# Expert phase: token transposes for experts 1 to 7 moved from TensorE/PSUM to VectorE 32×32 blocks through an SBUF staging tile, with expert 0 peeled from the loop

A Trainium2 kernel in raw Bass, reviewed for correctness before it was run.

## The reference

~~~python
import numpy as np
import jax
import jax.numpy as jnp
def _softmax(x, axis=-1):
    return jax.nn.softmax(x, axis=axis)
def _gelu(x):
    return jax.nn.gelu(x, approximate=True)
def _silu(x):
    return jax.nn.silu(x)
def _sigmoid(x):
    return jax.nn.sigmoid(x)
def _layernorm(x, axis=-1, eps=1e-05):
    m = jnp.mean(x, axis=axis, keepdims=True)
    v = jnp.var(x, axis=axis, keepdims=True)
    return (x - m) / jnp.sqrt(v + eps)
def _scatter_add(tgt, idx, src, axis=0):
    return tgt.at[idx].add(src)
def _segment_sum(src, seg, n):
    return jax.ops.segment_sum(src, seg, n)
kernel_name = 'mk_prb_d1_jaxref_r4_5bc7a8'
def setup_inputs(seed: int=0):
    np.random.seed(seed)
    _w = jnp.asarray
    def _L0_attn_setup():
        import jax, jax.numpy as jnp
        import numpy as np
        D_MODEL = 256
        N_HEADS = 16
        D_HEAD = D_MODEL // N_HEADS
        WIN = 64
        NEG_INF = -1e+30
        def _band_mask(nb: int):
            ti = jnp.arange(WIN)[:, None]
            tj = jnp.arange(2 * WIN)[None, :]
            base = (tj >= ti + 1) & (tj <= ti + WIN)
            first = base & (tj >= WIN)
            rest = jnp.broadcast_to(base, (nb - 1, WIN, 2 * WIN))
            return jnp.concatenate([first[None], rest], axis=0)
        key = jax.random.key(seed)
        k1, k2, k3 = jax.random.split(key, 3)
        B, L = (4, 1024)
        x = jax.random.normal(k1, (B, L, D_MODEL), dtype=jnp.float32)
        w_qkv = jax.random.normal(k2, (D_MODEL, 3 * D_MODEL), dtype=jnp.float32) * (1.0 / np.sqrt(D_MODEL))
        w_out = jax.random.normal(k3, (D_MODEL, D_MODEL), dtype=jnp.float32) * (1.0 / np.sqrt(D_MODEL))
        return {'x': x, 'w_qkv': w_qkv, 'w_out': w_out}
    _L0_attn_in = _L0_attn_setup()
    def _L0_ffn_setup():
        import jax, jax.numpy as jnp
        import numpy as np
        E = 8
        K = 2
        CAP_FACTOR = 1.0
        key = jax.random.key(seed)
        k0, k1, k2, k3 = jax.random.split(key, 4)
        B, S, M, H = (4, 512, 256, 1024)
        x = jax.random.normal(k0, (B, S, M), jnp.float32)
        wg = jax.random.normal(k1, (M, E), jnp.float32) * 0.02
        w1 = jax.random.normal(k2, (E, M, H), jnp.float32) * 0.02
        b1 = jnp.zeros((E, H), jnp.float32)
        w2 = jax.random.normal(k3, (E, H, M), jnp.float32) * 0.02
        b2 = jnp.zeros((E, M), jnp.float32)
        return {'x': x, 'wg': wg, 'w1': w1, 'b1': b1, 'w2': w2, 'b2': b2}
    _L0_ffn_in = _L0_ffn_setup()
    _d = {'L0_attn_x': _L0_attn_in['x'], 'L0_attn_w_qkv': _L0_attn_in['w_qkv'], 'L0_attn_w_out': _L0_attn_in['w_out'], 'L0_ffn_wg': _L0_ffn_in['wg'], 'L0_ffn_w1': _L0_ffn_in['w1'], 'L0_ffn_b1': _L0_ffn_in['b1'], 'L0_ffn_w2': _L0_ffn_in['w2'], 'L0_ffn_b2': _L0_ffn_in['b2']}
    _x0 = _d['L0_attn_x']
    _d['L0_attn_x'] = jax.random.normal(jax.random.fold_in(jax.random.key(seed), 1), (4, 1024, 256), dtype=_x0.dtype)
    del _x0
    return _d
def reference(L0_attn_x, L0_attn_w_qkv, L0_attn_w_out, L0_ffn_wg, L0_ffn_w1, L0_ffn_b1, L0_ffn_w2, L0_ffn_b2):
    def _L0_attn_ref(x, w_qkv, w_out):
        import jax, jax.numpy as jnp
        import numpy as np
        D_MODEL = 256
        N_HEADS = 16
        D_HEAD = D_MODEL // N_HEADS
        WIN = 64
        NEG_INF = -1e+30
        def _band_mask(nb: int):
            ti = jnp.arange(WIN)[:, None]
            tj = jnp.arange(2 * WIN)[None, :]
            base = (tj >= ti + 1) & (tj <= ti + WIN)
            first = base & (tj >= WIN)
            rest = jnp.broadcast_to(base, (nb - 1, WIN, 2 * WIN))
            return jnp.concatenate([first[None], rest], axis=0)
        B, L, D = x.shape
        nb = L // WIN
        qkv = (x @ w_qkv).reshape(B, L, 3, N_HEADS, D_HEAD)
        q, k, v = (qkv[:, :, 0], qkv[:, :, 1], qkv[:, :, 2])
        def to_blocks(t):
            return t.transpose(0, 2, 1, 3).reshape(B, N_HEADS, nb, WIN, D_HEAD)
        qb, kb, vb = (to_blocks(q), to_blocks(k), to_blocks(v))
        zero_blk = jnp.zeros_like(kb[:, :, :1])
        k_kv = jnp.concatenate([jnp.concatenate([zero_blk, kb[:, :, :-1]], axis=2), kb], axis=3)
        v_kv = jnp.concatenate([jnp.concatenate([zero_blk, vb[:, :, :-1]], axis=2), vb], axis=3)
        scale = 1.0 / np.sqrt(D_HEAD)
        scores = jnp.einsum('bhnqd,bhnkd->bhnqk', qb, k_kv) * scale
        scores = jnp.where(_band_mask(nb), scores, NEG_INF)
        attn = jax.nn.softmax(scores, axis=-1)
        ob = jnp.einsum('bhnqk,bhnkd->bhnqd', attn, v_kv)
        out = ob.reshape(B, N_HEADS, L, D_HEAD).transpose(0, 2, 1, 3).reshape(B, L, D)
        return out @ w_out
    def _L0_ffn_ref(x, wg, w1, b1, w2, b2):
        import jax, jax.numpy as jnp
        import numpy as np
        E = 8
        K = 2
        CAP_FACTOR = 1.0
        B, S, M = x.shape
        N = B * S
        capacity = int(CAP_FACTOR * K * N // E)
        xt = x.reshape(N, M)
        logits = xt @ wg
        scores = jax.nn.softmax(logits, axis=-1)
        topv, topi = jax.lax.top_k(scores, K)
        topv = topv / jnp.sum(topv, axis=-1, keepdims=True)
        masks = jax.nn.one_hot(topi.T, E, dtype=jnp.int32)
        flat = masks.reshape(K * N, E)
        locs = jnp.cumsum(flat, axis=0) - 1
        pos = jnp.sum(locs * flat, axis=-1).reshape(K, N).T
        valid = pos < capacity
        gate = topv * valid.astype(topv.dtype)
        pos_c = jnp.where(valid, pos, 0)
        xk = xt[:, None, :] * valid[..., None].astype(xt.dtype)
        disp = jnp.zeros((E, capacity, M), xt.dtype)
        disp = disp.at[topi, pos_c].add(xk)
        h = jax.nn.relu(jnp.einsum('ecm,emh->ech', disp, w1) + b1[:, None, :])
        y = jnp.einsum('ech,ehm->ecm', h, w2) + b2[:, None, :]
        out = jnp.sum(gate[..., None] * y[topi, pos_c], axis=1)
        return out.reshape(B, S, M)
    x = L0_attn_x
    xn = _layernorm(x, axis=-1)
    x = x + _L0_attn_ref(xn, L0_attn_w_qkv, L0_attn_w_out) + _L0_ffn_ref(xn, L0_ffn_wg, L0_ffn_w1, L0_ffn_b1, L0_ffn_w2, L0_ffn_b2)
    return x
_drawn_inputs = setup_inputs
def setup_inputs(seed=0):
    import zlib
    import numpy as np
    out = dict(_drawn_inputs(seed))
    spreads = {'L0_ffn_b1': (0.0, 0.1), 'L0_ffn_b2': (0.0, 0.1)}
    factors = {}
    for name, (base, spread) in spreads.items():
        noise = np.random.default_rng([zlib.crc32(name.encode()), seed]).standard_normal(out[name].shape)
        drawn = base * np.exp(spread * noise) if base else spread * noise
        out[name] = jnp.asarray(drawn.astype(out[name].dtype))
    for name, factor in factors.items():
        out[name] = (out[name] * factor).astype(out[name].dtype)
    return out
~~~

## The kernel before

This version passed the check below.

Parts that the change does not touch are left out, as marked.

~~~python
import concourse.bass as bass
from concourse import mybir
from contextlib import ExitStack
fp32 = mybir.dt.float32
fp32r = mybir.dt.float32r
bf16 = mybir.dt.bfloat16
u32 = mybir.dt.uint32
i32 = mybir.dt.int32
ALU = mybir.AluOpType
ACT = mybir.ActivationFunctionType
AX = mybir.AxisListType
P = 128
B, L, D = 4, 1024, 256
N = B * L
KD = D // P
NT = N // P
E, K, H = 8, 2, 1024
CAP = K * N // E
HC = H // P
ST = CAP // P
HALF = CAP // 2
NH, DH, WIN = 16, 16, 64
VP = 3 * DH
VW = NH // 2 * VP
NB = L // WIN
NEG = -1e30
EPS = 1e-5
BIG = 3e38
class Mem:
    pass
def value_cols(rows):
    return rows.rearrange("p (h s d) -> p h s d", s=3, d=DH)[:, :, 0:3:2, :]
def pad_cols(tiles):
    return tiles[:, :, :].rearrange("p t (h s d) -> p t h s d", s=3, d=DH)[:, :, :, 1, :]
def alone(eng, sem, value):
    eng.wait_ge(sem, value)
    eng.sem_inc(Mem.passed, 1)
def split_products(pe, out, pairs, n_start=True, n_stop=True):
    last, n = None, 3 * len(pairs)
    i = 0
# ... lines 41 to 45 left out
def norm_phase(nc, m, x, xn_dram, wg, b1, w_qkv, w_out, w1):
    G, C = 4, 4
    TURNS = NT // (G * C)
    ctx = ExitStack()
    with ctx:
        sb = lambda n, s, d: ctx.enter_context(nc.sbuf_tensor(n, s, d))
        sem = lambda n: ctx.enter_context(nc.semaphore(n))
        ps = lambda n: ctx.enter_context(nc.psum_tensor(n, [P, 512], fp32))
# ... lines 54 to 62 left out
        WARM = 20
        PAIRS = TURNS * C // 2
        ROOTS_AT = (1, 3, 4)
        ON_DVE = [((0,), (0, 1))] * (PAIRS - 1) + [((0, 1, 2), (0, 1, 2))]
        ON_ACT = [((1, 2), (2,))] * (PAIRS - 1) + [((), (3,))]
        ON_POOL = [((3,), (3,))] * (PAIRS - 1) + [((3,), ())]
# ... lines 69 to 88 left out
        TD = KD * C
        def normalise(eng, n, tiles):
            i, c = n // C, n % C
            for j in tiles:
                eng.tensor_scalar(xnb[c][:, i * G + j, :], xin[c][:, i * G + j, :], mean[:, n, j:j + 1], rstd[:, n, j:j + 1],
                                  ALU.subtract, ALU.mult).then_inc(norm_done[c], 1)
        @block.sync
        def _(sp):
# ... lines 97 to 111 left out
        def _(pool):
            pool.memset(m.eye[:, :], 0.0).then_inc(made, 1)
            pool.wait_ge(made, 1)
            pool.affine_select(out=m.eye[:, :], in_=m.eye[:, :], compare_op=ALU.not_equal, fill=1.0,
# ... lines 116 to 189 left out
        def _(act):
# ... lines 191 to 209 left out
            def logits_out(i):
                act.wait_ge(lT_done, i + 2)
                act.activation(lT[:, :], psL[:, :], ACT.Copy).then_inc(lT_copied, 1)
            def logits_in(i):
                act.wait_ge(l_done, i + 1)
                act.activation(m.logits[:, i * C * G:(i + 1) * C * G, :].rearrange("p (c j) e -> p j c e", c=C),
                               psX[:, :].rearrange("p (j c r) -> p j c r", j=G, c=C)[:, :, :, 0:E],
                               ACT.Copy).then_inc(l_copied, 1)
            roots(0)
            for n in range(TURNS * C):
# ... lines 220 to 226 left out
                for k in range(KD):
                    act.wait_ge(t_done, (i + 1) * TD + c * KD + k + 1)
                    act.activation(xT[:, T_OF(n), k, :], psT[c % 2 * 2 + k][:, :], ACT.Copy).then_inc(xT_done, 1)
                if c == 1 and i:
                    logits_in(i - 1)
# ... lines 232 to 234 left out
        def _(pe):
# ... lines 236 to 242 left out
            for i in range(TURNS):
                for c in range(C):
                    pe.wait_ge(norm_done[c], G * (i + 1))
                    pe.wait_ge(xT_done, i * TD + KD * (c + 1))
                    for k in range(KD):
                        for j in range(G):
                            last = pe.transpose(psT[c % 2 * 2 + k][:, j * P:(j + 1) * P],
                                                xnb[c][:, i * G + j, k * P:(k + 1) * P], m.eye[:, :])
                        last.then_inc(t_done, 1)
                pe.wait_ge(xT_done, 4 + (i + 1) * TD)
                pe.wait_ge(lT_copied, i + 1)
                for k in range(KD):
                    for c in range(C):
                        last = pe.matmul(psL[32 * c:32 * c + E, :], wgs[:, k, :], xT[:, T_OF(i * C + c), k, :],
                                         start=(k == 0), stop=(k == KD - 1))
                last.then_inc(lT_done, 1)
                pe.wait_ge(lT_copied, i + 2)
                pe.wait_ge(l_copied, i + 1)
                for j in range(G):
                    last = pe.transpose(psX[:, j * P:(j + 1) * P], lT[:, j * P:(j + 1) * P], m.eye[:, :])
                last.then_inc(l_done, 1)
            pe.wait_ge(w_in, 16)
            pe.transpose(psB[:, 0:E * HC], raw_b1[:, :], m.eye[0:E * HC, 0:E * HC]).then_inc(b1_t, 1)
def route_phase(nc, m, xn_dram, w2, b2):
    C = K * NT
    ctx = ExitStack()
    with ctx:
        sb = lambda n, s, d: ctx.enter_context(nc.sbuf_tensor(n, s, d))
        sem = lambda n: ctx.enter_context(nc.semaphore(n))
        ps = lambda n: ctx.enter_context(nc.psum_tensor(n, [P, 512], fp32))
# ... lines 273 to 292 left out
        R = 16
# ... lines 294 to 297 left out
        BY_DVE, BY_POOL, BY_ACT = slice(0, 4), range(4, 7), range(7, R)
        tabp = sb("r_tabp", [P, E * ST], fp32)
        KEYS = KD * len(m.early_k)
        K_DVE = (5, 7)
        kst = sb("r_kst", [P, KEYS, L // 2], fp32)
        pre_ps, tot_ps, tab_ps = ps("r_pre"), ps("r_tot"), ps("r_tab")
        UT, UL = L // 2 // P, L // 2
# ... lines 305 to 321 left out
        CONSTS = 7
# ... lines 323 to 346 left out
        def _(pool):
            it = dict(allow_small_or_imprecise_dtypes=True)
            pool.iota(iota_e8[:, :], pattern=[[1, E]], base=-E, channel_multiplier=0, **it).then_inc(consts, 1)
            pool.iota(iota_p[:, :], pattern=[[1, 1]], base=0, channel_multiplier=1, **it).then_inc(consts, 1)
# ... lines 351 to 360 left out
            pool.memset(m.vs0[0:WIN, 0, :], 0.0)
            pool.memset(pad_cols(m.va0), 0.0).then_inc(pads, 1)
            for g in range(C // R):
                pool.wait_ge(hot_a, g + 1)
                if g >= 2:
                    pool.wait_ge(hot_used, g - 1)
                for r in BY_POOL:
                    ins = pool.tensor_scalar(ohV[:, g % 2, r, 0, :], ohA[:, g % 2, r, :], float((g * R + r) % NT), 0.0,
                                             ALU.mult, ALU.add)
                ins.then_inc(hot_tile, 1)
            pool.wait_ge(m.tokens, 1)
            for j in range(ST // 2):
                pool.indirect_dma_start(m.xg[j][:, :], None, xn_dram,
                                        bass.IndirectOffsetOnAxis(ap=m.token_of[:, j:j + 1], axis=0))\
                    .then_inc(m.xg_in[j], 16)
        @block.scalar
        def _(act):
            act.wait_ge(consts, 2)
            act.activation(warm[:, :], iota_p[:, :], ACT.Exp, scale=0.0)
            act.wait_ge(sh_done, 1)
            act.activation(ex[:, :, :], shifted[:, :, :], ACT.Exp).then_inc(ex_done, 1)
            def key_copy(n):
                act.wait_ge(k_done, n + 1)
                key_copied(act.activation(kst[:, n, :], psK[n % 3][:, :], ACT.Copy), n)
            key_copy(0)
            key_copy(1)
            for n in range(4):
                act.wait_ge(item_done, n + 1)
                if n % 2 == 0:
                    for s in range(2):
                        ins = act.activation(m.q0[:, n // 2, :, s, :],
                                             psA[n % 2][:, :].rearrange("p (n t) -> p n t", t=WIN),
                                             ACT.Copy, scale=m.parity[:, s:s + 1])
                else:
                    ins = act.activation(m.k0[:, n // 2, WIN:WIN + UL], psA[n % 2][:, :], ACT.Copy)
                ins.then_inc(item_free, 1)
                if n % 2:
                    key_copy(2 + n // 2)
            for g in range(C // R):
# ... lines 400 to 402 left out
                for r in BY_ACT:
                    act.activation(ohV[:, g % 2, r, 0, :], ohA[:, g % 2, r, :], ACT.Copy, scale=float((g * R + r) % NT))
                act.activation(ohV[:, g % 2, :, 1, :], ohA[:, g % 2, :, :], ACT.Copy, scale=iota_p[:, 0:1])\
                    .then_inc(hot_place, 1)
                act.wait_ge(item_done, 4 + g + 1)
                act.activation(value_cols(m.va0[:, g, :]),
                               psA[g % 2][:, 0:D].rearrange("p (h s d) -> p h s d", s=2, d=DH), ACT.Copy).then_inc(item_free, 1)
            for n in range(4, KEYS):
                if n not in K_DVE:
                    key_copy(n)
        @block.tensor
        def _(pe):
            def keys(n, terms=range(KD)):
                unit, j = m.early_k[n // KD], n % KD
                if n >= 3 and terms[0] == 0:
                    pe.wait_ge(k_copied[n % 3], n // 3)
                for k in terms:
# ... lines 420 to 428 left out
            pe.matmul(pre_ps[:, :], tri[:, :], flat, start=True, stop=True)
            pe.matmul(tot_ps[:, :], ones[:, :], flat, start=True, stop=True).then_inc(sums_done, 1)
            for n in range(4):
                if n >= 2:
# ... lines 433 to 447 left out
            for g in range(C // R):
# ... lines 449 to 452 left out
                for r in range(R):
                    last = pe.matmul(tab_ps[:, 0:2 * E * ST], ohB[:, g % 2, :, r],
                                     ohV[:, g % 2, r, :, :].rearrange("p a c -> p (a c)"), start=False, stop=False)
                last.then_inc(hot_used, 1)
                if g < KD:
                    keys(4, (g,))
            pe.matmul(tab_ps[:, 0:2 * E * ST], zeros[:, :], zeros[:, :], start=False, stop=True).then_inc(tab_done, 1)
            for n in range(5, KEYS):
                keys(n)
        @block.vector
        def _(dve):
# ... lines 464 to 507 left out
            for g in range(C // R):
                if g >= 2:
                    dve.wait_ge(hot_used, g - 1)
                dve.tensor_tensor(ohA[:, g % 2, :, :], iota_a[:, :].unsqueeze(1).broadcast_to([P, R, E * ST]),
                                  along(abf[:, 0, :], g, slice(0, R)), ALU.is_equal).then_inc(hot_a, 1)
                dve.wait_ge(hot_a, g + 1)
                dve.tensor_tensor(ohV[:, g % 2, BY_DVE, 0, :], ohA[:, g % 2, BY_DVE, :],
                                  along(iota_t[:, :, :].rearrange("p k t -> p (k t)"), g, BY_DVE), ALU.mult)
                dve.tensor_tensor(ohB[:, g % 2, :, :], iota_b[:, :, :], wide(abf[:, 1, :], g, P), ALU.is_equal).then_inc(hot_b, 1)
            link(dve.tensor_scalar(valid[:, :], pos[:, :], float(CAP), None, ALU.is_lt))
            dve.tensor_tensor(m.gates[:, :], topv[:, :, :].rearrange("p k t -> p (k t)"), valid[:, :], ALU.mult)
            link(dve.tensor_tensor(kept[:, :], pos[:, :], valid[:, :], ALU.mult))
            link(dve.scalar_tensor_tensor(base[:, :], eid8[:, :, :].rearrange("p k t -> p (k t)"), float(CAP), kept[:, :],
                                          ALU.mult, ALU.add))
            link(dve.tensor_scalar(m.slots[:, :], base[:, :], float(E * CAP), None, ALU.add))
            dve.wait_ge(tab_done, 1)
            link(dve.tensor_copy(tabp[:, :], tab_ps[:, E * ST:2 * E * ST]))
# ... lines 525 to 529 left out
def moe_phase(nc, m, xn_dram, w1, w2, y_dram):
    YR, FR = len(m.y_out), 4
    ctx = ExitStack()
    with ctx:
        sb = lambda n, s, d: ctx.enter_context(nc.sbuf_tensor(n, s, d))
        sem = lambda n: ctx.enter_context(nc.semaphore(n))
        ps = lambda n: ctx.enter_context(nc.psum_tensor(n, [P, 512], fp32))
        raw1, raw2, w1h, w1l = m.raw1, m.raw2, m.w1h, m.w1l
        w2h, w2l = sb("m_w2h", [P, HC, D], fp32r), sb("m_w2l", [P, HC, D], fp32r)
        idx = sb("m_idx", [P, ST], u32)
        xg, xg_in = m.xg, m.xg_in
        xh, xl = sb("m_xh", [P, KD, CAP], fp32r), sb("m_xl", [P, KD, CAP], fp32r)
        hf = sb("m_hf", [P, FR, HALF], fp32)
        hh, hl = sb("m_hh", [P, 2, HC, HALF], fp32r), sb("m_hl", [P, 2, HC, HALF], fp32r)
        yb = m.yb
        psF = [ps(f"m_psF{i}") for i in range(4)]
        psY = [ps(f"m_psY{i}") for i in range(2)]
        psT = [ps(f"m_psT{i}") for i in range(2)]
        raw1_in, raw2_in, xnr_in = sem("m_raw1_in"), sem("m_raw2_in"), sem("m_xnr_in")
        w1h_done, w1l_done, w2h_done, w2l_done = (sem(f"m_{n}") for n in ("w1h_d", "w1l_d", "w2h_d", "w2l_d"))
        idx_done = sem("m_idx_done")
        t_done = sem("m_t_done")
        xh_done, xl_done = sem("m_xh_done"), sem("m_xl_done")
        f_done = sem("m_f_done")
        hh_done, hl_done = sem("m_hh_done"), sem("m_hl_done")
        y_done = sem("m_y_done")
        yb_done = sem("m_yb_done")
        y_out = m.y_out
        U = 2 * HC
        TG = 2 * KD
        EARLY = {3: 0, 5: 1}
        LATE = {3: 2, 5: 3}
        w1v = w1.rearrange("e (k p) h -> p (e k) h", p=P)
        w2v = w2.rearrange("e (c p) d -> p (e c) d", p=P)
        yv = y_dram.rearrange("(s p) d -> p s d", p=P)
        block = ctx.enter_context(nc.Block())
        def experts(eng, body):
            with eng.Fori(0, E - 1) as e:
                body(e, False)
            body(E - 1, True)
        @block.sync
        def _(sp):
            sp.sem_inc(raw1_in, 16)
            sp.sem_inc(raw2_in, 16)
            def body(e, last):
                if last:
                    ut = L // 2 // P
                    sp.dma_start(m.xnr[:, :, :], xn_dram.rearrange("(t p) d -> p t d", p=P)[:, ut:2 * ut, :])\
                        .then_inc(xnr_in, 16)
                else:
                    alone(sp, t_done, e * TG + KD)
                    alone(sp, w1h_done, e + 1)
                    alone(sp, w1l_done, e + 1)
                    sp.dma_start(raw1[:, :, :], w1v[:, bass.ds((e + 1) * KD, KD), :]).then_inc(raw1_in, 16)
                    alone(sp, w2h_done, (e + 1) * HC)
                    alone(sp, w2l_done, (e + 1) * HC)
                    sp.dma_start(raw2[:, :, :], w2v[:, bass.ds((e + 1) * HC, HC), :]).then_inc(raw2_in, 16)
                for s in range(ST):
                    alone(sp, yb_done, e * ST + s + 3)
                    sp.dma_start(yv[:, bass.ds(e * ST + s, 1), :], yb[:, s % YR:s % YR + 1, :]).then_inc(y_out[s % YR], 16)
            experts(sp, body)
            sp.wait_ge(xnr_in, 16)
        @block.gpsimd
        def _(pool):
            def gathers(e, first):
                rows = m.token_of if first else idx
                if not first:
                    alone(pool, t_done, e * TG)
                    pool.tensor_copy(idx[:, :], m.token_of[:, bass.ds(e * ST, ST)]).then_inc(idx_done, 1)
                    alone(pool, idx_done, e)
                for j in range(ST // 2 if first else 0, ST):
                    pool.indirect_dma_start(xg[j][:, :], None, xn_dram,
                                            bass.IndirectOffsetOnAxis(ap=rows[:, j:j + 1], axis=0))\
                        .then_inc(xg_in[j], 16)
            def split_w2(e, first):
                if not first:
                    alone(pool, y_done, (e + 1) * ST)
                alone(pool, raw2_in, (e + 1) * 16)
                for c in range(HC):
                    if c > 2:
                        alone(pool, hl_done, e * U + FR + 2 * c - 4)
                    pool.tensor_copy(w2h[:, c, :], raw2[:, c, :]).then_inc(w2h_done, 1)
                    alone(pool, w2h_done, e * HC + c + 1)
                    pool.tensor_tensor(w2l[:, c, :], raw2[:, c, :], w2h[:, c, :].bitcast(fp32), ALU.subtract)\
                        .then_inc(w2l_done, 1)
            gathers(0, True)
            split_w2(0, True)
            with pool.Fori(1, E) as e:
                gathers(e, False)
                split_w2(e, False)
        @block.scalar
        def _(act):
            def w1_high(e):
                act.wait_ge(raw1_in, (e + 1) * 16)
                act.activation(w1h[:, :, :], raw1[:, :, :], ACT.Copy).then_inc(w1h_done, 1)
            def x_high(e, groups):
                for g in groups:
                    act.wait_ge(t_done, e * TG + g + 1)
                    act.activation(xh[:, g % KD, (g // KD) * HALF:(g // KD + 1) * HALF], psT[g % 2][:, :], ACT.Copy)\
                        .then_inc(xh_done, 1)
            act.sem_inc(w1h_done, 1)
            x_high(0, range(KD))
            def body(e, last):
                for u in range(U):
                    act.wait_ge(f_done, e * U + u + 1)
                    alone(act, hl_done, e * U + u + 1)
                    bias = m.b1T[:, bass.ds(e * HC + u % HC, 1)]
                    act.activation(hf[:, u % FR, :], psF[u % 4][:, :], ACT.Relu, bias=bias)
                    if u == 0:
                        alone(act, y_done, (e + 1) * ST)
                    act.activation(hh[:, u // HC, u % HC, :], psF[u % 4][:, :], ACT.Relu, bias=bias)\
                        .then_inc(hh_done, 1)
                    if u in LATE:
                        x_high(e, (LATE[u],))
                if not last:
                    w1_high(e + 1)
                    x_high(e + 1, range(KD))
            experts(act, body)
        @block.vector
        def _(dve):
            def w1_low(e):
                dve.wait_ge(w1h_done, e + 1)
                dve.tensor_tensor(w1l[:, :, :], raw1[:, :, :], w1h[:, :, :].bitcast(fp32), ALU.subtract)\
                    .then_inc(w1l_done, 1)
            def x_low(e, groups):
                for g in groups:
                    k, half = g % KD, g // KD
                    dve.wait_ge(xh_done, e * TG + g + 1)
                    dve.tensor_tensor(xl[:, k, half * HALF:(half + 1) * HALF], psT[g % 2][:, :],
                                      xh[:, k, half * HALF:(half + 1) * HALF].bitcast(fp32), ALU.subtract)\
                        .then_inc(xl_done, 1)
            def y_row(e, s):
                dve.wait_ge(y_done, (e + 1) * ST + s + 1)
                dve.wait_ge(y_out[s % YR], 16 * (ST // YR * e + s // YR + 1))
                dve.tensor_tensor(yb[:, s % YR:s % YR + 1, :], psY[s % 2][:, 0:D].unsqueeze(1),
                                  m.b2b[:, bass.ds(e, 1), :], ALU.add).then_inc(yb_done, 1)
            dve.sem_inc(hl_done, FR)
            dve.sem_inc(yb_done, 2)
            for r in range(YR):
                dve.sem_inc(y_out[r], 16)
            dve.sem_inc(w1l_done, 1)
            x_low(0, range(KD))
            dve.wait_ge(m.k_out, 16 * KD * len(m.early_k))
            def body(e, last):
                for u in range(U):
                    dve.wait_ge(hh_done, e * U + u + 1)
                    dve.tensor_tensor(hl[:, u // HC, u % HC, :], hf[:, u % FR, :],
                                      hh[:, u // HC, u % HC, :].bitcast(fp32), ALU.subtract).then_inc(hl_done, 1)
                    if u in LATE:
                        x_low(e, (LATE[u],))
                for s in range(ST):
                    y_row(e, s)
                    if s == 1 and not last:
                        w1_low(e + 1)
                    if s in EARLY and not last:
                        x_low(e + 1, (EARLY[s],))
            experts(dve, body)
        @block.tensor
        def _(pe):
            def transposes(e, groups):
                for g in groups:
                    k, half = g % KD, g // KD
                    pe.wait_ge(xl_done, e * TG + g + 1)
                    for j in range(ST // 2):
                        if k == 0:
                            pe.wait_ge(xg_in[half * ST // 2 + j], (e + 1) * 16)
                        last = pe.transpose(psT[g % 2][:, j * P:(j + 1) * P],
                                            xg[half * ST // 2 + j][:, k * P:(k + 1) * P], m.eye[:, :])
                    last.then_inc(t_done, 1)
            pe.sem_inc(xl_done, 2)
            pe.sem_inc(y_done, ST)
            for j in range(ST // 2):
                pe.wait_ge(xg_in[j], 16)
                for k in range(KD):
                    last = pe.transpose(psT[k][:, j * P:(j + 1) * P], xg[j][:, k * P:(k + 1) * P], m.eye[:, :])
                    if j == ST // 2 - 1:
                        last.then_inc(t_done, 1)
            def body(e, last):
                pe.wait_ge(w1h_done, e + 1)
                pe.wait_ge(w1l_done, e + 1)
                for u in range(U):
                    half, c = u // HC, u % HC
                    if c == 0:
                        pe.wait_ge(xl_done, e * TG + 2 + KD * (half + 1))
                    pe.wait_ge(hl_done, e * U + u + 1)
                    cols = slice(half * HALF, (half + 1) * HALF)
                    split_products(pe, psF[u % 4][:, :],
                                   [(w1h[:, k, c * P:(c + 1) * P], w1l[:, k, c * P:(c + 1) * P],
                                     xh[:, k, cols], xl[:, k, cols]) for k in range(KD)]).then_inc(f_done, 1)
                    if u in LATE:
                        transposes(e, (LATE[u],))
                pe.wait_ge(w2h_done, (e + 1) * HC)
                pe.wait_ge(w2l_done, (e + 1) * HC)
                for s in range(ST):
                    half, j = s // (ST // 2), s % (ST // 2)
                    if j == 0:
                        pe.wait_ge(hl_done, e * U + FR + HC * (half + 1))
                    pe.wait_ge(yb_done, e * ST + s + 1)
                    split_products(pe, psY[s % 2][:, 0:D],
                                   [(hh[:, half, c, j * P:(j + 1) * P], hl[:, half, c, j * P:(j + 1) * P],
                                     w2h[:, c, :], w2l[:, c, :]) for c in range(HC)]).then_inc(y_done, 1)
                    if s in EARLY and not last:
                        transposes(e + 1, (EARLY[s],))
            experts(pe, body)
def attention_phase(nc, m, x, xn_dram, y_dram, out):
    UT = L // 2 // P
    UL = UT * P
    UB = UL // WIN
    BLK = 4
    STEPS = NH // 2 * UB // BLK
    UNITS = B * 2
    ALL = UNITS * STEPS
    GRP = 4
    GROUPS = ALL // GRP
    LAST_U, LAST_G = UNITS - 1, GROUPS - 1
    LAG_I, LAG_Q, LAG_RS, LAG_T, LAG_C, LAG_V, LAG_M = 1, 2, 2, 3, 4, 5, 8
    LAG_YS, LAG_YA, LAST = 5, 6, 10
    ITEMS = [("x", 0), ("x", 1), ("q", 0), ("k", 0), ("q", 1), ("k", 1)] + \
        [("v", t) for t in range(UT)] + [("o", t) for t in range(UT)]
    NI = len(ITEMS)
    V_FIRST = 2 + 2 * KD
    O_FIRST = V_FIRST + UT
    PRO = NI - UT
    PARTS = {"x": UT, "q": 3 * KD, "k": 3 * KD, "o": KD, "v": 3 * KD}
    COST = {"x": 0.5, "q": 1, "k": 1, "o": 2, "v": 0.5}
    def plan(kinds, share):
        parts_at, done_at = [[] for _ in range(STEPS)], [[] for _ in range(STEPS)]
        at, spent = 0, 0
        for i, (kind, _) in enumerate(ITEMS):
            if kind not in kinds:
                continue
            for part in range(PARTS[kind]):
                while at < STEPS - 1 and spent >= sum(share[:at + 1]) - 1e-6:
                    at += 1
                parts_at[at].append((i, part))
# ... lines 765 to 767 left out
    PLANS = (plan("xqkvo", [4, 0, 4, 4, 4, 4, 4, 4] + [3, 4, 3, 4, 3, 4, 3, 4]),
# ... lines 769 to 771 left out
    def present(w, i):
        if ITEMS[i][0] == "k" and w + 1 in m.early_k:
            return False
        return 0 < w if ITEMS[i][0] == "o" else w < UNITS - 1
    count, bank_for, before = {}, {}, [PRO // 2] * 2
# ... lines 777 to 784 left out
    PR, PTR, YG = 8, 8, 4
    ctx = ExitStack()
    with ctx:
        sb = lambda n, s, d: ctx.enter_context(nc.sbuf_tensor(n, s, d))
        sem = lambda n: ctx.enter_context(nc.semaphore(n))
        ps = lambda n: ctx.enter_context(nc.psum_tensor(n, [P, 512], fp32))
# ... lines 791 to 836 left out
        rr_dram = nc.dram_tensor("recip_scratch", (2, 2 * GRP, BLK * WIN), fp32, kind="Internal").ap()
# ... lines 838 to 854 left out
        def _(sp):
# ... lines 856 to 860 left out
            def spread(n):
# ... lines 862 to 866 left out
                for q in range(4):
                    rows = slice(32 * q + GRP * BLK * r, 32 * q + GRP * BLK * (r + 1))
                    sp.dma_start(to[:, :, q // 2, q % 2, :], rrow[r][rows, :]).then_inc(rr_in[r], 16)
                sp.wait_ge(rr_in[r], 64 * (n // 2 + 1))
                if n >= 2:
# ... lines 872 to 965 left out
        def _(act):
# ... lines 967 to 969 left out
            def read_item(w, i, kind, j):
# ... lines 971 to 978 left out
                if kind == "x":
                    act.activation(xTh[:, j, :], psA[bank][:, :], ACT.Copy).then_inc(x_high, 1)
                elif kind == "q":
                    if w > 0:
                        act.wait_ge(q_done, KD * (w - 1) + j + 1)
                    act.activation(qp[:, j, :], psA[bank][:, :], ACT.Copy).then_inc(item_free[bank], 1)
                else:
                    act.activation(value_cols(va[u][:, j, :]), psA[bank][:, 0:D].rearrange("p (h s d) -> p h s d", s=2, d=DH),
                                   ACT.Copy).then_inc(item_free[bank], 1)
            for t in range(ALL):
                for w, i, kind, j in ended(t):
# ... lines 990 to 996 left out
            g = ALL - 2
            act.wait_ge(t_done, g + 1)
            act.activation(pT[:, g % PTR, :, :].rearrange("p c q -> p (c q)"), psP[g % 2][:, :], ACT.Copy).then_inc(pT_last, 1)
            act.wait_ge(o_full, LAST_G - 1)
            act.wait_ge(wide_out, 1)
            act.activation(rall[LAST_G % 2][:, :], psR[:, :], ACT.Copy).then_inc(rall_last, 1)
        @block.vector
        def _(dve):
# ... lines 1005 to 1011 left out
            def read_item(w, i, kind, j):
                u, bank = (w + 1) % 2, bank_for[w, i]
                if kind == "x":
                    dve.wait_ge(x_high, (w + 1) * KD + j + 1)
                    dve.tensor_tensor(xTl[:, j, :], psA[bank][:, :], xTh[:, j, :].bitcast(fp32), ALU.subtract)\
                        .then_inc(item_free[bank], 1)
# ... lines 1018 to 1038 left out
            def reciprocals(n):
# ... lines 1040 to 1043 left out
                dve.reciprocal(rsum[:, half * GRP * BLK:(half + 1) * GRP * BLK].rearrange("p (c j) -> p c j", j=BLK),
                               sums[:, half * GRP:(half + 1) * GRP, :]).then_inc(rsum_done, 1)
                dve.wait_ge(rsum_done, n + 2)
            def copy(g):
                dve.wait_ge(t_done, g + 1)
                dve.tensor_copy(pT[:, g % PTR, :, :].rearrange("p c q -> p (c q)"), psP[g % 2][:, :])\
                    .then_inc(pT_done, 1)
            dve.memset(rsum[:, :], 1.0).then_inc(rsum_done, 1)
            dve.tensor_tensor(fold[:, :], m.eye[:, 0:WIN], m.eye[:, WIN:P], ALU.add).then_inc(fold_done, 1)
            for t in range(ALL):
                maxima(t)
# ... lines 1055 to 1085 left out
        def _(pe):
            def product(w, i, parts, groups=None):
                kind, j = ITEMS[i]
                bank, n = bank_for[w, i], count[w, i]
# ... lines 1090 to 1118 left out
                if parts[-1] == PARTS[kind] - 1:
                    last.then_inc(item_done[bank], 1)
            for i in range(2):
                pe.sem_inc(item_done[i], PRO // 2)
            def scores(t):
# ... lines 1124 to 1139 left out
                for j in range(BLK):
                    blk = half * BLK + j
                    for i in range(2):
# ... lines 1143 to 1147 left out
                        if j == BLK - 1:
                            ins.then_inc(s_done, 1)
            def turn(g):
                pe.wait_ge(exp_done, (g + 1) * BLK)
                if g > 1:
                    pe.wait_ge(pT_done, g - 1)
                for j in range(BLK):
                    ins = pe.transpose(psP[g % 2][:, j * P:(j + 1) * P], pr[:, g % PR, j, :], m.eye[:, :])
                ins.then_inc(t_done, 1)
            def values(n):
                w, s = n * GRP // STEPS, n * GRP % STEPS
# ... lines 1159 to 1177 left out
            for t in range(ALL):
# ... lines 1179 to 1188 left out
                if n is not None:
                    values(n)
            turn(ALL - 3)
            values(LAST_G - 1)
            turn(ALL - 2)
            product(UNITS, O_FIRST, range(KD))
            turn(ALL - 1)
            pe.wait_ge(fold_done, 1)
            pe.wait_ge(wide_done, 2)
            for j in range(BLK):
                ins = pe.matmul(psR[:, j * WIN:(j + 1) * WIN], wide[:, j, :], fold[:, :], start=True, stop=True)
            ins.then_inc(wide_out, 1)
            product(UNITS, O_FIRST + 1, range(KD))
# ... lines 1202 to 1205 left out
def build(nc, x, w_qkv, w_out, wg, w1, b1, w2, b2, out):
    ctx = ExitStack()
    with ctx:
        sb = lambda n, s, d: ctx.enter_context(nc.sbuf_tensor(n, s, d))
        xn_dram = nc.dram_tensor("xn_scratch", (N, D), fp32, kind="Internal").ap()
        y_dram = nc.dram_tensor("y_scratch", (E * CAP, D), fp32, kind="Internal").ap()
        m = Mem()
        Mem.passed = ctx.enter_context(nc.semaphore("waits_passed"))
        m.eye = sb("eye", [P, P], fp32)
        m.mask = sb("mask", [P, 2, 2 * WIN], fp32)
        m.logits = sb("logits", [P, NT, E], fp32)
# ... lines 1217 to 1222 left out
        m.y_out = [ctx.enter_context(nc.semaphore(f"y_out{i}")) for i in range(4)]
        tiles, tokens = L // 2 // P, L // 2
        m.xnr, m.va0, m.vs0 = (sb(n, [P, tiles, w], fp32) for n, w in (("xnr", D), ("va0", VW), ("vs0", VW)))
        m.q0 = sb("q0", [P, 2, tokens // WIN, 2, WIN], fp32)
        m.k0 = sb("k0", [P, 2, WIN + tokens], fp32)
        m.parity = sb("parity", [P, 2], fp32)
        m.shift_in = ctx.enter_context(nc.semaphore("shift_in"))
        m.early_k = range(4, 2 * B)
        m.k_dram = nc.dram_tensor("k_scratch", (KD * len(m.early_k), P, tokens), fp32, kind="Internal").ap()
        m.k_out = ctx.enter_context(nc.semaphore("k_out"))
        with ExitStack() as inner:
            m.b1T = inner.enter_context(nc.sbuf_tensor("b1T", [P, E * HC], fp32))
            m.b2b = inner.enter_context(nc.sbuf_tensor("b2b", [P, E, D], fp32))
            m.raw1 = inner.enter_context(nc.sbuf_tensor("raw1", [P, KD, H], fp32))
            m.raw2 = inner.enter_context(nc.sbuf_tensor("raw2", [P, HC, D], fp32))
            m.w1h = inner.enter_context(nc.sbuf_tensor("w1h", [P, KD, H], fp32r))
            m.w1l = inner.enter_context(nc.sbuf_tensor("w1l", [P, KD, H], fp32r))
            m.xg = [inner.enter_context(nc.sbuf_tensor(f"xg{j}", [P, D], fp32)) for j in range(ST)]
            m.xg_in = [inner.enter_context(nc.semaphore(f"xg_in{j}")) for j in range(ST)]
            m.tokens = inner.enter_context(nc.semaphore("tokens"))
            with ExitStack() as early:
                m.raw_qkv = early.enter_context(nc.sbuf_tensor("raw_qkv", [P, KD, 3 * D], fp32))
                m.xTh0 = early.enter_context(nc.sbuf_tensor("xTh0", [P, KD, L // 2], fp32r))
                m.xTl0 = early.enter_context(nc.sbuf_tensor("xTl0", [P, KD, L // 2], fp32r))
                m.xT = early.enter_context(nc.sbuf_tensor("xT", [P, 5, KD, tokens], fp32))
                m.xT_slot = lambda n: n if n <= 4 else n - 4
                norm_phase(nc, m, x, xn_dram, wg, b1, w_qkv, w_out, w1)
                route_phase(nc, m, xn_dram, w2, b2)
            moe_phase(nc, m, xn_dram, w1, w2, y_dram)
        attention_phase(nc, m, x, xn_dram, y_dram, out)
_INS = ['L0_attn_x', 'L0_attn_w_qkv', 'L0_attn_w_out', 'L0_ffn_wg', 'L0_ffn_w1', 'L0_ffn_b1', 'L0_ffn_w2',
        'L0_ffn_b2']
def kernel(**inputs):
    import numpy as _np
    import concourse.bacc as _bacc
    from concourse import mybir as _mybir
    from concourse.bass_utils import run_bass_kernel_spmd as _run
    nc = _bacc.Bacc("TRN2", target_bir_lowering=False, num_devices=1)
    arrays, args = {}, []
    for name in _INS:
        a = _np.ascontiguousarray(inputs[name])
        arrays[f"in_{name}"] = a
        args.append(nc.dram_tensor(f"in_{name}", a.shape, _mybir.dt.from_np(a.dtype), kind="ExternalInput").ap())
    o = nc.dram_tensor("out_0", (B, L, D), fp32, kind="ExternalOutput").ap()
# ... lines 1267 to 1270 left out
~~~

## The change

The change takes the per-expert transposes of gathered token rows off TensorE, leaving it free for the split matmuls. While expert e's output rows are evacuated, VectorE transposes expert e+1's rows in 32×32 blocks from `xg` into a half-capacity SBUF tile `xt`. ScalarE then rounds each half to `xh`, and VectorE forms `xl` with one wide instruction per half. Expert 0 keeps the TensorE path, so its body is peeled out of the loop, and `xg` becomes one tensor so that a single instruction spans four token tiles.

~~~diff
--- before.py
+++ after.py
@@ -369,9 +369,9 @@
                                              ALU.mult, ALU.add)
                 ins.then_inc(hot_tile, 1)
             pool.wait_ge(m.tokens, 1)
             for j in range(ST // 2):
-                pool.indirect_dma_start(m.xg[j][:, :], None, xn_dram,
+                pool.indirect_dma_start(m.xg[:, j, :], None, xn_dram,
                                         bass.IndirectOffsetOnAxis(ap=m.token_of[:, j:j + 1], axis=0))\
                     .then_inc(m.xg_in[j], 16)
         @block.scalar
         def _(act):
@@ -538,8 +538,9 @@
         w2h, w2l = sb("m_w2h", [P, HC, D], fp32r), sb("m_w2l", [P, HC, D], fp32r)
         idx = sb("m_idx", [P, ST], u32)
         xg, xg_in = m.xg, m.xg_in
         xh, xl = sb("m_xh", [P, KD, CAP], fp32r), sb("m_xl", [P, KD, CAP], fp32r)
+        xt = sb("m_xt", [P, KD, HALF], fp32)
         hf = sb("m_hf", [P, FR, HALF], fp32)
         hh, hl = sb("m_hh", [P, 2, HC, HALF], fp32r), sb("m_hl", [P, 2, HC, HALF], fp32r)
         yb = m.yb
         psF = [ps(f"m_psF{i}") for i in range(4)]
@@ -556,23 +557,25 @@
         yb_done = sem("m_yb_done")
         y_out = m.y_out
         U = 2 * HC
         TG = 2 * KD
-        EARLY = {3: 0, 5: 1}
         LATE = {3: 2, 5: 3}
+        QUARTERS = {0: (0,), 2: (1,), 3: (2, 3), 5: (1,), 6: (2, 3)}
+        LOW_AT = {4: 0, 7: 1}
         w1v = w1.rearrange("e (k p) h -> p (e k) h", p=P)
         w2v = w2.rearrange("e (c p) d -> p (e c) d", p=P)
         yv = y_dram.rearrange("(s p) d -> p s d", p=P)
         block = ctx.enter_context(nc.Block())
         def experts(eng, body):
-            with eng.Fori(0, E - 1) as e:
+            body(0, False, True)
+            with eng.Fori(1, E - 1) as e:
                 body(e, False)
             body(E - 1, True)
         @block.sync
         def _(sp):
             sp.sem_inc(raw1_in, 16)
             sp.sem_inc(raw2_in, 16)
-            def body(e, last):
+            def body(e, last, first=False):
                 if last:
                     ut = L // 2 // P
                     sp.dma_start(m.xnr[:, :, :], xn_dram.rearrange("(t p) d -> p t d", p=P)[:, ut:2 * ut, :])\
                         .then_inc(xnr_in, 16)
@@ -597,9 +600,9 @@
                     alone(pool, t_done, e * TG)
                     pool.tensor_copy(idx[:, :], m.token_of[:, bass.ds(e * ST, ST)]).then_inc(idx_done, 1)
                     alone(pool, idx_done, e)
                 for j in range(ST // 2 if first else 0, ST):
-                    pool.indirect_dma_start(xg[j][:, :], None, xn_dram,
+                    pool.indirect_dma_start(xg[:, j, :], None, xn_dram,
                                             bass.IndirectOffsetOnAxis(ap=rows[:, j:j + 1], axis=0))\
                         .then_inc(xg_in[j], 16)
             def split_w2(e, first):
                 if not first:
@@ -626,11 +629,14 @@
                 for g in groups:
                     act.wait_ge(t_done, e * TG + g + 1)
                     act.activation(xh[:, g % KD, (g // KD) * HALF:(g // KD + 1) * HALF], psT[g % 2][:, :], ACT.Copy)\
                         .then_inc(xh_done, 1)
+            def half_high(e, half):
+                act.wait_ge(t_done, e * TG + KD * (half + 1))
+                act.activation(xh[:, :, half * HALF:(half + 1) * HALF], xt[:, :, :], ACT.Copy).then_inc(xh_done, KD)
             act.sem_inc(w1h_done, 1)
             x_high(0, range(KD))
-            def body(e, last):
+            def body(e, last, first=False):
                 for u in range(U):
                     act.wait_ge(f_done, e * U + u + 1)
                     alone(act, hl_done, e * U + u + 1)
                     bias = m.b1T[:, bass.ds(e * HC + u % HC, 1)]
@@ -638,13 +644,14 @@
                     if u == 0:
                         alone(act, y_done, (e + 1) * ST)
                     act.activation(hh[:, u // HC, u % HC, :], psF[u % 4][:, :], ACT.Relu, bias=bias)\
                         .then_inc(hh_done, 1)
-                    if u in LATE:
+                    if first and u in LATE:
                         x_high(e, (LATE[u],))
                 if not last:
                     w1_high(e + 1)
-                    x_high(e + 1, range(KD))
+                    for half in range(2):
+                        half_high(e + 1, half)
             experts(act, body)
         @block.vector
         def _(dve):
             def w1_low(e):
@@ -657,8 +664,26 @@
                     dve.wait_ge(xh_done, e * TG + g + 1)
                     dve.tensor_tensor(xl[:, k, half * HALF:(half + 1) * HALF], psT[g % 2][:, :],
                                       xh[:, k, half * HALF:(half + 1) * HALF].bitcast(fp32), ALU.subtract)\
                         .then_inc(xl_done, 1)
+            def turn(e, half, quarters):
+                tiles = slice(half * ST // 2, (half + 1) * ST // 2)
+                for a in quarters:
+                    if a == 0:
+                        for j in range(ST // 2):
+                            dve.wait_ge(xg_in[half * ST // 2 + j], (e + 1) * 16)
+                    rows = slice(32 * a, 32 * a + 32)
+                    for b in range(P // 32):
+                        cols = slice(32 * b, 32 * b + 32)
+                        ins = dve.transpose(xt[cols, :, :].rearrange("p k (j t) -> p k j t", t=P)[:, :, :, rows],
+                                            xg[rows, tiles, :].rearrange("p j (k d) -> p k j d", k=KD)[:, :, :, cols])
+                if quarters[-1] == 3:
+                    ins.then_inc(t_done, KD)
+            def half_low(e, half):
+                dve.wait_ge(xh_done, e * TG + KD * (half + 1))
+                cols = slice(half * HALF, (half + 1) * HALF)
+                dve.tensor_tensor(xl[:, :, cols], xt[:, :, :], xh[:, :, cols].bitcast(fp32), ALU.subtract)\
+                    .then_inc(xl_done, KD)
             def y_row(e, s):
                 dve.wait_ge(y_done, (e + 1) * ST + s + 1)
                 dve.wait_ge(y_out[s % YR], 16 * (ST // YR * e + s // YR + 1))
                 dve.tensor_tensor(yb[:, s % YR:s % YR + 1, :], psY[s % 2][:, 0:D].unsqueeze(1),
@@ -669,21 +694,27 @@
                 dve.sem_inc(y_out[r], 16)
             dve.sem_inc(w1l_done, 1)
             x_low(0, range(KD))
             dve.wait_ge(m.k_out, 16 * KD * len(m.early_k))
-            def body(e, last):
+            def body(e, last, first=False):
                 for u in range(U):
                     dve.wait_ge(hh_done, e * U + u + 1)
                     dve.tensor_tensor(hl[:, u // HC, u % HC, :], hf[:, u % FR, :],
                                       hh[:, u // HC, u % HC, :].bitcast(fp32), ALU.subtract).then_inc(hl_done, 1)
-                    if u in LATE:
+                    if first and u in LATE:
                         x_low(e, (LATE[u],))
                 for s in range(ST):
                     y_row(e, s)
-                    if s == 1 and not last:
+                    if last:
+                        continue
+                    if s in QUARTERS:
+                        turn(e + 1, s // 4, QUARTERS[s])
+                    if s == 1:
                         w1_low(e + 1)
-                    if s in EARLY and not last:
-                        x_low(e + 1, (EARLY[s],))
+                    if s in LOW_AT:
+                        half_low(e + 1, LOW_AT[s])
+                    if s == 4:
+                        turn(e + 1, 1, (0,))
             experts(dve, body)
         @block.tensor
         def _(pe):
             def transposes(e, groups):
@@ -693,19 +724,19 @@
                     for j in range(ST // 2):
                         if k == 0:
                             pe.wait_ge(xg_in[half * ST // 2 + j], (e + 1) * 16)
                         last = pe.transpose(psT[g % 2][:, j * P:(j + 1) * P],
-                                            xg[half * ST // 2 + j][:, k * P:(k + 1) * P], m.eye[:, :])
+                                            xg[:, half * ST // 2 + j, k * P:(k + 1) * P], m.eye[:, :])
                     last.then_inc(t_done, 1)
             pe.sem_inc(xl_done, 2)
             pe.sem_inc(y_done, ST)
             for j in range(ST // 2):
                 pe.wait_ge(xg_in[j], 16)
                 for k in range(KD):
-                    last = pe.transpose(psT[k][:, j * P:(j + 1) * P], xg[j][:, k * P:(k + 1) * P], m.eye[:, :])
+                    last = pe.transpose(psT[k][:, j * P:(j + 1) * P], xg[:, j, k * P:(k + 1) * P], m.eye[:, :])
                     if j == ST // 2 - 1:
                         last.then_inc(t_done, 1)
-            def body(e, last):
+            def body(e, last, first=False):
                 pe.wait_ge(w1h_done, e + 1)
                 pe.wait_ge(w1l_done, e + 1)
                 for u in range(U):
                     half, c = u // HC, u % HC
@@ -715,9 +746,9 @@
                     cols = slice(half * HALF, (half + 1) * HALF)
                     split_products(pe, psF[u % 4][:, :],
                                    [(w1h[:, k, c * P:(c + 1) * P], w1l[:, k, c * P:(c + 1) * P],
                                      xh[:, k, cols], xl[:, k, cols]) for k in range(KD)]).then_inc(f_done, 1)
-                    if u in LATE:
+                    if first and u in LATE:
                         transposes(e, (LATE[u],))
                 pe.wait_ge(w2h_done, (e + 1) * HC)
                 pe.wait_ge(w2l_done, (e + 1) * HC)
                 for s in range(ST):
@@ -727,10 +758,8 @@
                     pe.wait_ge(yb_done, e * ST + s + 1)
                     split_products(pe, psY[s % 2][:, 0:D],
                                    [(hh[:, half, c, j * P:(j + 1) * P], hl[:, half, c, j * P:(j + 1) * P],
                                      w2h[:, c, :], w2l[:, c, :]) for c in range(HC)]).then_inc(y_done, 1)
-                    if s in EARLY and not last:
-                        transposes(e + 1, (EARLY[s],))
             experts(pe, body)
 def attention_phase(nc, m, x, xn_dram, y_dram, out):
     UT = L // 2 // P
     UL = UT * P
@@ -1236,9 +1265,9 @@
             m.raw1 = inner.enter_context(nc.sbuf_tensor("raw1", [P, KD, H], fp32))
             m.raw2 = inner.enter_context(nc.sbuf_tensor("raw2", [P, HC, D], fp32))
             m.w1h = inner.enter_context(nc.sbuf_tensor("w1h", [P, KD, H], fp32r))
             m.w1l = inner.enter_context(nc.sbuf_tensor("w1l", [P, KD, H], fp32r))
-            m.xg = [inner.enter_context(nc.sbuf_tensor(f"xg{j}", [P, D], fp32)) for j in range(ST)]
+            m.xg = inner.enter_context(nc.sbuf_tensor("xg", [P, ST, D], fp32))
             m.xg_in = [inner.enter_context(nc.semaphore(f"xg_in{j}")) for j in range(ST)]
             m.tokens = inner.enter_context(nc.semaphore("tokens"))
             with ExitStack() as early:
                 m.raw_qkv = early.enter_context(nc.sbuf_tensor("raw_qkv", [P, KD, 3 * D], fp32))
~~~

## The check

The check is the build for the chip, then a run in the instruction-level simulator with its race detector on. The run must end, and the outputs must be finite and agree with the reference within bounds. The ways it can end:

A. it passes
B. a data race: two accesses to the same memory (SBUF, PSUM or DRAM) that nothing orders, a PSUM bank conflict among them
C. a semaphore race: a wait that different increments can meet, or an increment or clear that is not ordered with a wait and can change what the wait sees
D. deadlock or hang: instructions wait on each other for ever, whether the build finds the cycle, the simulator stops, or the run times out
E. NaN or inf turns up in an output or on the way
F. wrong values: finite, but they differ from the reference by more than the check allows
G. a read of memory that was never written or still holds another tile's data, or an access out of bounds
H. the build refuses the kernel: no space, an operand or instruction that the hardware rules do not allow, or a check of the builder such as low-precision accumulation
I. the chip stops the program with an error

## The review, before the run

Constants: KD=2, ST=8, HALF=512, U=16, TG=4.

**`xt` reuse (highest logical risk).** VectorE writes half 0 at s=0, 2 and 3. ScalarE reads it in `half_high`, and VectorE reads it in `half_low` at s=4. VectorE starts half 1 only after `half_low`, whose `dve.wait_ge(xh_done, e * TG + KD * (half + 1))` proves that ScalarE has finished reading. The read-after-write on VectorE itself goes through `t_done`, ScalarE and `xh_done`, so it does not rest on program order. What remains is a same-engine write-after-read: `half_low(e+1, 0)` followed by `turn(e + 1, 1, (0,))`, held only by in-order execution. That is the safe direction on an in-order engine. The next expert's s=0 write follows `half_low(.., 1)` at s=7 and a full u loop.

**`t_done`.** TensorE adds 2 in the prologue and 2 at u=3 and 5 of expert 0, giving 4. VectorE then adds KD twice per expert. Expert 1 ends at 8 and expert 7 at 32. The gather wait `e * TG` therefore still means every tile of expert e-1 has been read. Two engines now increment this semaphore. VectorE's first increment follows `y_done` of expert 0, which TensorE raises after its last transpose, so the increments are ordered.

**`xh_done` and `xl_done`.** `xh_done` reaches 4 after expert 0, then 6 and 8. `half_low(1, ·)` waits for 6 and 8. `xl_done` is 2+4=6 after expert 0, then 8 and 10. TensorE's `e * TG + 2 + KD * (half + 1)` gives 8 and 10 for e=1.

**`xg` and `idx`.** `turn(e+1)` waits for `xg_in` at (e+2)*16 on the four tiles of its half, at quarter 0 of each half. Gathers for e+1 need only `t_done` of expert e and `split_w2(e)`. The latter needs ten `hl` tiles of expert e, produced before VectorE enters the s loop.

**Deadlock.** The chain is `turn` half 0 at s=3, `half_high` 0, `half_low` 0 at s=4, `turn` half 1 ending at s=6, `half_high` 1, `half_low` 1 at s=7. `w1_high` precedes both `half_high` calls, so `w1_low` at s=1 is served. Output rows need only TensorE and the output DMAs, so no cycle appears.

**`xh`, `xl`, `w1h` overwrite.** ScalarE has waited for `f_done` at u=15, and VectorE for the matching `hh_done`. TensorE's reads are finished.

**Layout.** The block of `xg[32a.., j, k*128+32b..]` goes to `xt[32b.., k, j*128+32a..]`. The Trainium skill's "VectorE: DVE Perf Modes" page says this transpose works in independent 32×32 blocks. Each instruction covers eight such blocks in [32, 2, 4, 32] on both sides. All 16 (a, b) pairs run per half, so `xt` is fully written before any read. Each pattern has 32 partitions in dim 0 and three free dims.

**Numerics.** The same values reach the same high/low split. `xh` and `xl` are still written as fp32r.

**Peeled loop.** All four bodies accept `first`, and `Fori(1, E - 1)` plus the two explicit calls covers 0 to 7. PSUM use only shrinks.

**Space.** `xt` adds 4 KiB per partition. The visible tensors live in this phase come to about 187 KiB. Assuming 4 KiB for `yb`, about 12 KiB of split QKV weights, 2 KiB of output weights and small tables, the total is near 206 KiB. The skill's "SBUF — State Buffer" page puts about 208 KiB usable. It probably fits, narrowly, and some allocations are not shown.

**Builder rules.** `.then_inc(t_done, KD)` and its two siblings increment by 2 from compute instructions, and the visible compute code otherwise uses 1. `sem_inc(hl_done, FR)` shows that larger steps exist. The fp32 multi-dim `dve.transpose` is also new here.

Least trust: the build side, meaning SBUF headroom for `xt`, the transpose operands and the increment of 2. The same-engine reuse of `xt` at s=4 comes next.

A 0.69, B 0.07, C 0.03, D 0.03, E 0.01, F 0.03, G 0.01, H 0.12, I 0.01

Forecast: A.

## The result

The version failed with a data race.

~~~text
RaceCondition: Single-core race (core 0)
WRITE(m_xt) without proper synchronization with prior op READ(m_xt) which is DVE instruction #183, but this WRITE is only synchronized with DVE instructions through #181.
Prior Instruction I-1739 : DVE TensorTensor out=[dt.float32r@m_xl_set:[[2048, 128], [1024, 2], [1, 512]]] in=[dt.float32@m_xt_set:[[1024, 128], [1, 1024]], dt.float32@m_xh_set:[[2048, 128], [1024, 2], [1, 512]]] op=AluOpType.subtract  update:S[m_xl_done]+=2
Current Instruction I-1744 : DVE StreamTranspose wait:S[xg_in7]>=32 out=[dt.float32@m_xt_set:[[1024, 32], [128, 8], [1, 32]]] in=[dt.float32@xg_set+1024:[[2048, 32], [128, 2], [256, 4], [1, 32]]] 
~~~

## The repair

A later version passed the same check. Against the failing version:

~~~diff
--- before.py
+++ after.py
@@ -663,18 +663,19 @@
                     k, half = g % KD, g // KD
                     dve.wait_ge(xh_done, e * TG + g + 1)
                     dve.tensor_tensor(xl[:, k, half * HALF:(half + 1) * HALF], psT[g % 2][:, :],
                                       xh[:, k, half * HALF:(half + 1) * HALF].bitcast(fp32), ALU.subtract)\
                         .then_inc(xl_done, 1)
             def turn(e, half, quarters):
                 tiles = slice(half * ST // 2, (half + 1) * ST // 2)
                 for a in quarters:
                     if a == 0:
+                        dve.wait_ge(xl_done, e * TG + KD * (half + 1))
                         for j in range(ST // 2):
                             dve.wait_ge(xg_in[half * ST // 2 + j], (e + 1) * 16)
                     rows = slice(32 * a, 32 * a + 32)
                     for b in range(P // 32):
                         cols = slice(32 * b, 32 * b + 32)
                         ins = dve.transpose(xt[cols, :, :].rearrange("p k (j t) -> p k j t", t=P)[:, :, :, rows],
                                             xg[rows, tiles, :].rearrange("p j (k d) -> p k j d", k=KD)[:, :, :, cols])
                 if quarters[-1] == 3:
                     ins.then_inc(t_done, KD)
~~~

## Why

**The two instructions.** The message names a VectorE subtract that reads all of `m_xt` and then a VectorE transpose that writes part of it. The subtract writes `m_xl` from column 0 and carries `S[m_xl_done]+=2`, so it is `half_low` for half 0. The transpose reads `xg` from element 1024, which is tile 4 (4 × 256), so it belongs to half 1. Its wait `S[xg_in7]>=32` is `(e + 1) * 16` with e = 1. Both therefore serve expert 1 and were issued by the peeled `body(0, False, True)` at s = 4:

- `half_low(e + 1, LOW_AT[s])` reads `xt`;
- `turn(e + 1, 1, (0,))` overwrites `xt`; its first block is a = 0, b = 0.

`xt` holds only one half (`[P, KD, HALF]`), so half 1 lands on the bytes of half 0.

**What VectorE has waited for.** Between the two calls the only waits are the four on `xg_in[4]` to `xg_in[7]`. Those show that gathers have landed; they say nothing about the subtract. The latest knowledge VectorE has of its own work comes from `dve.wait_ge(xh_done, e * TG + KD * (half + 1))`, inside `half_low` before the subtract. ScalarE raised `xh_done` after waiting for `t_done`, which the last transpose of `turn(1, 0, (2, 3))` raised at s = 3.

The instructions after that transpose are the `y_row(0, 4)` add, then the subtract. If the tool numbers only data instructions, the transpose is #181, the add #182 and the subtract #183. That fits "only synchronized with DVE instructions through #181". Issue order on one engine does not count as ordering here.

**Why half 0 was already ordered.** The message says nothing of half 0, whose first rewrite comes later. `turn(e + 1, 0, …)` overwrites what `half_low(e, 1)` read. At u = 8 of expert e, TensorE waits for `xl_done` at `e * TG + 2 + 2 * KD`. It then raises `f_done`, ScalarE raises `hh_done`, and VectorE waits for that before its s loop. This round trip through other engines orders the reuse.

**The repair.** It adds one line, `dve.wait_ge(xl_done, e * TG + KD * (half + 1))`, when a = 0. For expert 1, half 1, it waits for 8. `xl_done` is 2 from `pe.sem_inc(xl_done, 2)`, 4 after `x_low(0, range(KD))`, 6 after the two LATE groups of expert 0, and 8 only when `half_low(1, 0)` completes.

In general the value before `turn(e, half)` is 2 + 4e + 2·half, which equals the awaited value because KD = 2. The wait cannot be met without the preceding `half_low` (for expert 1, half 0, the last `x_low`), and needs nothing issued later on VectorE, so it adds no cycle. Quarters 1 to 3 are issued behind it on the same engine.

The wait cures the race: the write starts only after the reader's completion. For half 0 it repeats an order that already held. The same omission recurs for experts 2 to 7, in the loop trips e = 1 to 6; the message names only the first. The increments by KD and the size of `xt` are unchanged in the repair.

**Not settled.** How the tool numbers its instructions is inferred from the count above. Whether the failing version would have given right values is not run.

## On a chip

Nothing shown settles whether a chip would be harmed: the Trainium skill's "VectorE: DVE Perf Modes" page measures stale data for a same-engine read-after-write without a semaphore, but gives no case of a write following a read. By that page's rule for held instructions this first transpose is not held, since its input and output start in the same quadrant as those of the subtract, so it may start early. If it overtook the subtract's reads, `xl` would silently get wrong low parts.

## The review in hindsight

The review found the exact pair and cleared it: "held only by in-order execution. That is the safe direction on an in-order engine." It assumed that issue order on VectorE orders a later write behind an earlier read. It quoted no line for that, gave B 0.07 and put the build side first in least trust.

One sentence earlier it had praised the read-after-write because it "does not rest on program order". The same standard applied here would have failed the reuse. The code also shows that this kernel waits on an engine's own semaphore: `dve.wait_ge(hot_a, g + 1)` follows the VectorE instruction that raises `hot_a`, and `alone(pool, idx_done, e)` does the same on GpSimd, both before a read of what was just written.

Asking which wait between `half_low` and `turn(e + 1, 1, (0,))` could report the subtract gives only `xg_in`, so none. `xl_done` was already raised by the subtract but awaited only by TensorE. The half 0 reuse was accepted on "a full u loop"; that was right, but the order comes from TensorE's `xl_done` wait there, which the review did not trace.

## What to carry to other kernels

When work moves from two engines onto one, look again at every buffer that is now read and then rewritten by that engine, since cross-engine semaphores that used to order the reuse may be gone. For each rewrite, name the wait or explicit drain that shows completion of each reader, the engine's own earlier instruction included; the race detector here did not accept issue order. A round trip through other engines can supply that order, as it did for half 0, but only if counting the semaphore values shows that it covers the reader.
